# A change to a kernel

A Trainium2 kernel in raw Bass. Each change is traced through the code before it is run; then its result is given, and at the end why.

## The inputs

From the reference program:

~~~python
kernel_name = 'mk_recurrent_d2_jaxref_r8_b9d7a4'
~~~

The reference program's inputs, by name, type and shape:

~~~text
L0_attn_x: float32 [2, 1024, 256]
L0_attn_Wq: float32 [2048, 256]
L0_attn_Wk: float32 [512, 256]
L0_attn_Wv: float32 [512, 256]
L0_attn_Wo: float32 [256, 2048]
L0_ffn_gate_weight: float32 [8, 256]
L0_ffn_gate_up_weights: float32 [8, 352, 256]
L0_ffn_down_weights: float32 [8, 256, 176]
L0_ffn_shared_gate_up: float32 [704, 256]
L0_ffn_shared_down: float32 [256, 352]
L1_attn_W_in: float32 [8224, 256]
L1_attn_W_out: float32 [256, 2048]
L1_attn_gamma: float32 [2048]
L1_attn_beta: float32 [2048]
L1_attn_D: float32 [32, 64]
L1_ffn_wq_gate: int32 [704, 256]
L1_ffn_s_gate: float32 [704]
L1_ffn_wq_up: int32 [704, 256]
L1_ffn_s_up: float32 [704]
L1_ffn_wq_down: int32 [256, 704]
L1_ffn_s_down: float32 [256]
~~~

## The kernel

This version passes the check below. Parts that the changes do not touch are left out, as marked.

~~~python
from contextlib import ExitStack
import numpy as np
import concourse.bass as bass
from concourse import mybir
P = 128
F32 = mybir.dt.float32
F32R = mybir.dt.float32r
I32 = mybir.dt.int32
ALU = mybir.AluOpType
ACT = mybir.ActivationFunctionType
AX = mybir.AxisListType
B = 2
T = 1024
DM = 256
KT = DM // P
NC = T // P
HALF = 512
INNER = 2048
NT = INNER // P
KVH, REP = 4, 4
ROT = REP + 1
QKV = (REP + 2) * P
NE = 8
FE = 176
FG = 2 * FE
G0, G1 = NE // 2 + 1, 2
GRP = G0 + G1
DT = 3
HP = 16
XZBC = 4 * P
EARLY = 3
SH = 32
LN_EPS = 1e-5
DEN_EPS = 1e-6
ZERO_POINT = 128.0
SPLITS = ((0, 0), (0, 1), (1, 0))
PHASES = 7
CONSTS = 7
RAWS = G0 + KVH + G1 + HP
PARTS = 3
def split_ffn0(b, g):
    return b * (RAWS + (PARTS - 1) * KVH) + g
def split_qkv(b, i, part):
    return split_ffn0(b, G0) + PARTS * i + part
def split_ffn1(b, k):
    return split_qkv(b, KVH, 0) + k
def split_ssm(b, h):
    return split_ffn1(b, G1) + h
class Event:
    def __init__(self, sem, credit):
        self.sem, self.credit = sem, credit
    def done(self, n):
        return n + 1 + self.credit
    def free(self, n, depth):
        return n + 1 + self.credit - depth
def following(g, c, steps):
    return (g, c + steps) if c + steps < NC else (g + 1, c + steps - NC)
def build(nc, a):
    with ExitStack() as ctx:
        events = {}
        def event(name, owner, credit=16):
            e = Event(ctx.enter_context(nc.semaphore(name)), credit)
            events.setdefault(owner, []).append(e)
            return e
        def sem(name):
            return ctx.enter_context(nc.semaphore(name))
        def fixed(name, shape, dt=F32):
            return ctx.enter_context(nc.sbuf_tensor(name, shape, dt))
# ... lines 69 to 96 left out
        def group():
            made = ExitStack()
            def shared(name, shape, dt=F32):
                return made.enter_context(nc.sbuf_tensor(name, shape, dt))
            return made, shared
        done, shared = group()
# ... lines 103 to 105 left out
        done, shared = group()
# ... lines 107 to 120 left out
        assert nc.sbuf_base <= y_bytes_end
        done.close()
        ctx.enter_context(nc.sbuf_tensor("y_place", [P, NC * INNER], F32))
        done, shared = group()
        w_qkv = [shared(f"w_qkv_{s}", [P, KT, QKV], F32R) for s in ("hi", "lo")]
        qT = shared("qT", [P, REP, T])
        kT = shared("kT", [P, T])
        k_tok = shared("k_tok", [P, NC, P])
        v_tok = shared("v_tok", [P, NC, P + 1])
        vT = shared("vT", [P, HALF])
        cos = shared("cos", [P, T])
        sin = shared("sin", [P, T])
        ra = shared("ra", [P, 2, HALF])
        rb = shared("rb", [P, 2, HALF])
        mt = shared("mt", [P, 2, REP * P])
        done.close()
        done, shared = group()
        w_in = [[shared(f"w_in_{s}0", [P, KT, XZBC], F32R) for s in ("hi", "lo")]]
        cT = shared("cT", [P, T])
        dec = shared("dec", [P, 2, T])
        lmat = shared("lmat", [P, 2, T])
        pdec = shared("pdec", [P, T])
        xz_x = shared("xz_x", [P, 2, 2 * P])
        d_row = shared("d_row", [P, 2, P])
        ssm_early_end = nc.sbuf_base
        w_in.append([shared(f"w_in_{s}1", [P, KT, XZBC], F32R) for s in ("hi", "lo")])
        bT = shared("bT", [P, T])
        cTp = shared("cTp", [P, T])
        b_tok = shared("b_tok", [P, NC, P])
        sz = shared("sz", [P, 2, P])
        xw = shared("xw", [P, 2, P])
        xd = shared("xd", [P, 2, P])
        yg = shared("yg", [P, 2, P])
        mt1 = shared("mt1", [P, 2, 2, HALF])
        done.close()
        done, shared = group()
        dec_e = shared("dec_e", [SH, T])
        dec_t = shared("dec_t", [SH, T])
        dec_s = shared("dec_s", [SH, T])
        dec_p = shared("dec_p", [SH, T])
        done.close()
        done, shared = group()
        pad = (ssm_early_end - nc.sbuf_base) // 4
        shared("below", [P, pad])
        gu1 = [shared(f"gu1_{s}", [P, KT, 2 * FG], F32R) for s in ("hi", "lo")]
        gu_f = shared("gu_f", [P, KT, 2 * FG])
        s_gu0 = shared("s_gu0", [P, 2 * FG])
        s_dn = shared("s_dn", [P, DM])
        done.close()
        done, shared = group()
        yn = shared("yn", [P, 2, INNER])
        yT = shared("yT", [P, 2, NT, P])
# ... lines 173 to 177 left out
        ps = ctx.enter_context(nc.psum_tensor("ps", [P, 8, 512], F32))
        dec_dram = nc.dram_tensor("dec_dram", (2, SH, T), F32, kind="Internal").ap()
# ... lines 180 to 183 left out
        dec_in, dec_out, d_in = [sem("dec_in0"), sem("dec_in1")], sem("dec_out"), [sem("d_in0"), sem("d_in1")]
# ... lines 185 to 211 left out
        s_loga, s_dec = event("s_loga", "pe"), event("s_dec", "act")
        s_scan = event("s_scan", "dve")
        s_pb, s_pc, s_b, s_c = event("s_pb", "pe"), event("s_pc", "pe"), event("s_b", "act"), event("s_c", "act")
# ... lines 215 to 217 left out
        s_sc, s_mt, s_up, s_st = event("s_sc", "pe"), event("s_mt", "dve"), event("s_up", "pe"), event("s_st", "dve")
# ... lines 219 to 222 left out
        def start(eng, owner):
            for e in events[owner]:
                eng.sem_inc(e.sem, e.credit)
        def end_phase(eng, b, phase):
            eng.drain().then_inc(phase_end, 1)
            eng.wait_ge(phase_end, 4 * (b * PHASES + phase + 1))
        block = ctx.enter_context(nc.Block())
        @block.sync
        def _(sp):
            def weights(n, src, cols):
                sp.wait_ge(w_split.sem, w_split.done(n - 1))
                sp.dma_start(w_raw[:, 0:cols], src).then_inc(w_raw_in, 16)
            def down(slot, src):
                sp.dma_start(dn_raw[:, slot], src).then_inc(dn_in[slot], 16)
            def down_split(b, g):
                sp.wait_ge(dn_lo.sem, dn_lo.done(b * GRP + g))
            def phase_over(b, phase):
                sp.wait_ge(phase_end, 4 * (b * PHASES + phase + 1))
# ... lines 241 to 247 left out
            for b in range(0, B):
# ... lines 249 to 280 left out
                sp.wait_ge(s_prep, 5 * (b + 1))
                sp.dma_start(dec_dram[0], dec_t[:]).then_inc(dec_out, 16)
                sp.dma_start(dec_dram[1], dec_p[:]).then_inc(dec_out, 16)
                sp.wait_ge(dec_out, 32 * (b + 1))
                for h in range(HP):
                    n = b * HP + h
# ... lines 287 to 289 left out
                    for hf in range(2):
                        u = 2 * n + hf
                        toks = slice(hf * HALF, (hf + 1) * HALF)
                        sp.wait_ge(s_scan.sem, s_scan.done(2 * (u - 2) + 1))
                        sp.dma_start(dec[:, :, toks], dec_dram[0, 2 * h:2 * h + 2, toks].partition_broadcast(P)).then_inc(dec_in[hf], 16)
                        sp.wait_ge(s_st.sem, s_st.done(4 * (u - 2) + 3))
                        for k in range(2):
                            sp.dma_start(pdec[64 * k:64 * k + 64, toks],
                                         dec_dram[1, 2 * h + k:2 * h + k + 1, toks].broadcast_to([64, HALF])).then_inc(pdec_in[hf], 16)
                for j in range(NC // 2):
                    sp.wait_ge(o_res.sem, o_res.done((b * 2 + 1) * NC + 2 * j + 1))
# ... lines 301 to 305 left out
        def _(pool):
            start(pool, "pool")
            def split_lo(n, lo, raw, hi):
                pool.wait_ge(w_hi.sem, w_hi.done(n))
                nc.gpsimd.tensor_tensor(lo, raw, hi, ALU.subtract).then_inc(w_split.sem, 1)
            for b in range(0, B):
                pool.wait_ge(init_step, 2)
                nc.gpsimd.memset(gate[:], 0.0)
                nc.gpsimd.memset(hid[:, :, FG:DT * P], 0.0).then_inc(gate_zero.sem, 1)
                raw = w_raw[:, 0:KT * 2 * FG].rearrange("p (k c) -> p k c", k=KT)
                split_lo(split_ffn0(b, 0), gu[0][1][:], raw, gu[0][0][:])
# ... lines 317 to 322 left out
                def qkv_lo(i, part):
                    cols = slice(part * 2 * P, (part + 1) * 2 * P)
                    split_lo(split_qkv(b, i, part), w_qkv[1][:, :, cols], raw[:, :, cols], w_qkv[0][:, :, cols])
# ... lines 326 to 328 left out
                def att_rotate(n, hf, r):
                    step, k = (2 * n + hf) * ROT + r, (hf * ROT + r) % 2
                    pool.wait_ge(a_mul.sem, a_mul.done(step))
                    nc.gpsimd.tensor_tensor(rb[:, k], ra[:, k], rb[:, k], ALU.add).then_inc(a_rot.sem, 1)
                def att_head(i, last):
                    n = b * KVH + i
# ... lines 335 to 339 left out
                                att_rotate(n + hf, 1 - hf, r)
                        if not last and hf == 0:
                            for part in range(1, PARTS):
                                qkv_lo(i + 1, part)
                        if not last:
                            att_rotate(n + 1, hf, 0)
                for r in range(ROT):
                    att_rotate(b * KVH, 0, r)
                att_rotate(b * KVH, 1, 0)
                for i in range(0, KVH - 1):
                    att_head(i, False)
                att_head(KVH - 1, True)
                end_phase(pool, b, 2)
                split_lo(split_ffn1(b, 0), gu1[1][:], gu_f[:], gu1[0][:])
                end_phase(pool, b, 3)
                nc.gpsimd.memset(gate[:], 0.0)
                nc.gpsimd.memset(hid[:, :, FG:DT * P], 0.0).then_inc(gate_zero.sem, 1)
                split_lo(split_ffn1(b, 1), gu[1][1][:], gu_f[:], gu[1][0][:])
                nc.gpsimd.memset(xz_x[:, :, 64:192], 0.0)
                pool.drain().then_inc(own_pool, 1)
                raw = w_raw[:, 0:KT * XZBC].rearrange("p (k c) -> p k c", k=KT)
                split_lo(split_ssm(b, 0), w_in[0][1][:], raw, w_in[0][0][:])
                end_phase(pool, b, 4)
                def ssm_pairs(i, last_pairs):
                    for w in range(2):
                        n = b * HP + 2 * i + w
                        following = w == 0 or not last_pairs
                        for c in range(NC):
                            m, s = n * NC + c, c % 2
                            pool.wait_ge(s_xcopy.sem, s_xcopy.done(m))
                            if c == 0:
                                pool.wait_ge(d_in[w], 16 * (b * (HP // 2) + i + 1))
                            pool.wait_ge(s_yg.sem, s_yg.free(m, 2))
                            nc.gpsimd.tensor_tensor(xd[:, s].rearrange("p (h c) -> p h c", c=64),
                                                    xz_x[:, s, :].rearrange("p (h c) -> p h c", c=64)[:, 0:4:3, :],
                                                    d_row[:, w].rearrange("p (h c) -> p h c", c=64), ALU.mult).then_inc(s_xd.sem, 1)
                            pool.wait_ge(s_sz.sem, s_sz.done(m))
                            pool.wait_ge(s_yg.sem, s_yg.done(m))
                            nc.gpsimd.tensor_tensor(y[:, c, bass.ds((2 * i + w) * P, P)], yg[:, s], sz[:, s], ALU.mult).then_inc(s_out.sem, 1)
                            if following and c < 4:
                                k, half = c // 2, slice(c % 2 * 2 * P, (c % 2 + 1) * 2 * P)
                                if c == 0:
                                    pool.wait_ge(w_hi.sem, w_hi.done(split_ssm(b, 2 * i + w + 1)))
                                ins = nc.gpsimd.tensor_tensor(w_in[1 - w][1][:, k, half], raw[:, k, half], w_in[1 - w][0][:, k, half], ALU.subtract)
                                if c == 3:
# ... lines 385 to 391 left out
        def _(pe):
            start(pe, "pe")
            def three_passes(out, left, right):
                steps = [(k, l, r) for k in range(KT) for l, r in SPLITS]
                for j, (k, l, r) in enumerate(steps):
                    mm = nc.tensor.matmul(out, left(l, k), right(r, k), start=(j == 0), stop=(j == len(steps) - 1))
                return mm
            def ln_transposes(n, s):
                pe.wait_ge(ln_xn.sem, ln_xn.done(n))
                pe.wait_ge(ln_lo.sem, ln_lo.free(n, 2))
                for k in range(KT):
                    mm = nc.tensor.transpose(ps[:, 6 + s, k * P:(k + 1) * P], xn[:, s, k * P:(k + 1) * P], ident4[:, 0:P])
                mm.then_inc(ln_tr.sem, 1)
            def gate_up(b, g, c, weights, split):
                n = (b * GRP + g) * NC + c
                if c == 0:
                    pe.wait_ge(w_hi.sem, w_hi.done(split))
                    pe.wait_ge(w_split.sem, w_split.done(split))
                pe.wait_ge(f_hid.sem, f_hid.done(n - 2))
                for j in range(2):
                    mm = three_passes(ps[:, 2 * (c % 2) + j, 0:FG],
                                      lambda l, k: xnT[l][:, k, c * P:(c + 1) * P],
                                      lambda r, k: weights[r][:, k, j * FG:(j + 1) * FG])
                mm.then_inc(f_gu.sem, 1)
            def hid_turn(b, g, c):
                n = (b * GRP + g) * NC + c
                pe.wait_ge(f_hid.sem, f_hid.done(n))
                pe.wait_ge(f_low.sem, f_low.done(n - 2))
                for t in range(DT):
                    mm = nc.tensor.transpose(ps[:, 4 + c % 2, t * P:(t + 1) * P], hid[:, c % 2, t * P:(t + 1) * P], ident4[:, 0:P])
                mm.then_inc(f_tr.sem, 1)
            def down(b, g, c, slot):
                n = (b * GRP + g) * NC + c
# ... lines 425 to 431 left out
                for j, (t, l, r) in enumerate(steps):
                    mm = nc.tensor.matmul(ps[:, 6 + c % 2, 0:DM], hidT[l][:, c % 2, t * P:(t + 1) * P], dn[slot][r][:, t, :],
                                          start=(j == 0), stop=(j == len(steps) - 1))
                mm.then_inc(f_dn.sem, 1)
            def ffn_group(b, g, slot, weights, split, last=False):
                for c in range(NC):
                    if c + 2 < NC or not last:
                        g2, c2 = following(g, c, 2)
                        gate_up(b, g2, c2, weights[c + 2 >= NC], split + (c + 2 >= NC))
                    if c + 1 < NC or not last:
                        hid_turn(b, *following(g, c, 1))
                    down(b, g, c, slot)
            def out_proj(b, layer):
                def turn(c, s):
                    n = (b * 2 + layer) * NC + c
                    for q in range(4):
                        pe.wait_ge(o_yn.sem, o_yn.done(4 * n + q))
                        pe.wait_ge(o_yT.sem, o_yT.done(4 * n + q - 4))
                        for t in range(4):
                            mm = nc.tensor.transpose(ps[:, q, t * P:(t + 1) * P], yn[:, s, (4 * q + t) * P:(4 * q + t + 1) * P], ident4[:, 0:P])
                        mm.then_inc(o_tr.sem, 1)
                def project(c, s):
                    n = (b * 2 + layer) * NC + c
                    pe.wait_ge(o_yT.sem, o_yT.done(4 * n + 3))
                    pe.wait_ge(o_sg.sem, o_sg.done(n - 2))
                    for t in range(NT):
                        mm = nc.tensor.matmul(ps[:, 4 + s, 0:DM], yT[:, s, t, :], w_out[:, t, :], start=(t == 0), stop=(t == NT - 1))
                    mm.then_inc(o_mm.sem, 1)
                def step(c, s, first=False, last=False):
                    if not last:
                        turn(c + 1, 1 - s)
                    project(c, s)
                    if layer == 0 and not first:
                        ln_transposes((b * 2 + 1) * NC + c - 1, 1 - s)
# ... lines 466 to 476 left out
            for b in range(0, B):
# ... lines 478 to 497 left out
                def att_project(n, i, hf, t):
                    u = 2 * n + hf
                    if hf == 0 and t % 2 == 0:
                        pe.wait_ge(w_hi.sem, w_hi.done(split_qkv(b, i, t // 2)))
                        pe.wait_ge(w_split.sem, w_split.done(split_qkv(b, i, t // 2)))
                    if t == 3:
                        pe.wait_ge(a_vT.sem, a_vT.done(u))
                    else:
                        pe.wait_ge(a_mul.sem, a_mul.done(u * ROT + (-2, -1, 0, None, 1, 2)[t]))
                    three_passes(ps[:, t % 2, :], lambda l, k: w_qkv[l][:, k, t * P:(t + 1) * P],
                                 lambda r, k: xnT[r][:, k, hf * HALF:(hf + 1) * HALF]).then_inc(a_proj.sem, 1)
                def v_turn(n, hf):
                    u = 2 * n + hf
                    pe.wait_ge(a_vT.sem, a_vT.done(u))
                    pe.wait_ge(a_kv.sem, a_kv.done(2 * u - 1))
                    for c in range(4):
                        mm = nc.tensor.transpose(ps[:, 7, c * P:(c + 1) * P], vT[:, c * P:(c + 1) * P], ident4[:, 0:P])
                    mm.then_inc(a_trv.sem, 1)
                def k_turn(n, hf):
                    u = 2 * n + hf
                    pe.wait_ge(a_qk.sem, a_qk.done(u * ROT))
                    pe.wait_ge(a_kv.sem, a_kv.done(2 * u))
                    for c in range(4):
                        mm = nc.tensor.transpose(ps[:, 7, c * P:(c + 1) * P], kT[:, (4 * hf + c) * P:(4 * hf + c + 1) * P], ident4[:, 0:P])
                    mm.then_inc(a_trk.sem, 1)
                def att_score(n, c):
                    m = n * NC + c
                    if c % 4 == 0:
                        pe.wait_ge(a_qk.sem, a_qk.done((2 * n + c // 4) * ROT + ROT - 1))
                    pe.wait_ge(a_mt.sem, a_mt.done(m - 2))
                    nc.tensor.matmul(ps[:, 2 + c % 2, :], kT[:, c * P:(c + 1) * P], qT[:, :, c * P:(c + 1) * P],
                                     start=True, stop=True).then_inc(a_sc.sem, 1)
                def att_update(n, c):
                    m = n * NC + c
                    if c % 4 == 0:
                        pe.wait_ge(a_kv.sem, a_kv.done(2 * (2 * n + c // 4) + 1))
                    if c == NC - 1:
                        return
                    pe.wait_ge(a_st.sem, a_st.done(m - 1))
                    nc.tensor.matmul(ps[:, 6, 0:P + 1], k_tok[:, c, :], v_tok[:, c, :], start=True, stop=True).then_inc(a_up.sem, 1)
                def att_numerator(n, c):
                    m = n * NC + c
                    pe.wait_ge(a_mt.sem, a_mt.done(m))
                    pe.wait_ge(a_st.sem, a_st.done(m - 1))
                    pe.wait_ge(a_out.sem, a_out.done(m - 1))
                    for h in range(REP):
                        out = ps[:, 4 + h // 2, (h % 2) * (P + 1):(h % 2 + 1) * (P + 1)]
                        nc.tensor.matmul(out, mt[:, c % 2, h * P:(h + 1) * P], v_tok[:, c, :], start=True, stop=False)
                        mm = nc.tensor.matmul(out, qT[:, h, c * P:(c + 1) * P], att_state[:, c % 2, :], start=False, stop=True)
                    mm.then_inc(a_nd.sem, 1)
                def att_head(i, last):
                    n = b * KVH + i
# ... lines 550 to 595 left out
                for hf in range(2):
                    mm = three_passes(ps[:, 6 + hf, :], lambda l, k: w_dec[l][:, k, :],
                                      lambda r, k: xnT[r][:, k, hf * HALF:(hf + 1) * HALF])
                mm.then_inc(s_loga.sem, 1)
                gate_up(b, G0, 0, gu1, split_ffn1(b, 0))
                gate_up(b, G0, 1, gu1, split_ffn1(b, 0))
# ... lines 602 to 606 left out
                def ssm_weights(h):
                    pe.wait_ge(w_hi.sem, w_hi.done(split_ssm(b, h)))
                    pe.wait_ge(w_split.sem, w_split.done(split_ssm(b, h)))
                def project_b(u, w, hf):
                    pe.wait_ge(s_btok.sem, s_btok.done(u - 1))
                    three_passes(ps[:, 0, :], lambda l, k: w_in[w][l][:, k, 2 * P:3 * P],
                                 lambda r, k: xnT[r][:, k, hf * HALF:(hf + 1) * HALF]).then_inc(s_pb.sem, 1)
                def project_c(u, w, hf):
                    pe.wait_ge(s_cp.sem, s_cp.done(u - 1))
                    three_passes(ps[:, 1, :], lambda l, k: w_in[w][l][:, k, 3 * P:4 * P],
                                 lambda r, k: xnT[r][:, k, hf * HALF:(hf + 1) * HALF]).then_inc(s_pc.sem, 1)
                def b_turn(u, hf):
                    pe.wait_ge(s_b.sem, s_b.done(u))
                    for c in range(4):
                        mm = nc.tensor.transpose(ps[:, 0, c * P:(c + 1) * P], bT[:, (4 * hf + c) * P:(4 * hf + c + 1) * P], ident4[:, 0:P])
                    mm.then_inc(s_trb.sem, 1)
                def project_xz(m, w, c):
                    pe.wait_ge(s_sz.sem, s_sz.done(m - 2))
                    three_passes(ps[:, 2 + c % 2, 0:2 * P], lambda l, k: xnT[l][:, k, c * P:(c + 1) * P],
                                 lambda r, k: w_in[w][r][:, k, 0:2 * P]).then_inc(s_xz.sem, 1)
                def unit_scores(u, hf):
                    pe.wait_ge(s_c.sem, s_c.done(u))
                    pe.wait_ge(s_b.sem, s_b.done(u))
                    pe.wait_ge(s_mt.sem, s_mt.done(2 * u - 1))
                    for j in range(4):
                        toks = slice((4 * hf + j) * P, (4 * hf + j + 1) * P)
                        for h in range(2):
                            q = slice(64 * h, 64 * h + 64)
                            mm = nc.tensor.matmul(ps[:, 4 + h, j * P:(j + 1) * P], bT[q, toks], cT[q, toks], start=True, stop=True)
                    mm.then_inc(s_sc.sem, 1)
                def ssm_update(u, m, c):
                    if c % 4 == 0:
                        pe.wait_ge(s_btok.sem, s_btok.done(u))
                    if c == NC - 1:
                        return
                    pe.wait_ge(s_xw.sem, s_xw.done(m))
                    pe.wait_ge(s_st.sem, s_st.done(m - 1))
                    nc.tensor.matmul(ps[:, 7, 0:P], b_tok[:, c, :], xw[:, c % 2, :], start=True, stop=True).then_inc(s_up.sem, 1)
                def ssm_outputs(u, m, c):
                    out = ps[:, 6, 0:P]
                    pe.wait_ge(s_xcopy.sem, s_xcopy.done(m))
                    pe.wait_ge(s_yg.sem, s_yg.done(m - 1))
                    for h in range(2):
                        if c % 4 == 0:
                            pe.wait_ge(s_mt.sem, s_mt.done(2 * u + h))
                        nc.tensor.matmul(out, mt1[:, u % 2, h, c % 4 * P:(c % 4 + 1) * P], xz_x[:, c % 2, h * P:(h + 1) * P],
                                         start=(h == 0), stop=False)
                    if c % 4 == 0:
                        pe.wait_ge(s_cp.sem, s_cp.done(u))
                    pe.wait_ge(s_st.sem, s_st.done(m - 1))
                    nc.tensor.matmul(out, cTp[:, c * P:(c + 1) * P], ssm_state[:, c % 2, :], start=False, stop=True).then_inc(s_y.sem, 1)
                def ssm_unit(u):
                    hf = u % 2
                    n, ahead = u // 2 - b * HP, u < 2 * HP * (b + 1) - 1
                    nw, nhf = (n + hf) % 2, 1 - hf
                    for j in range(4):
                        c, m = 4 * hf + j, 4 * u + j
                        if ahead and j == 3:
                            b_turn(u + 1, nhf)
                        if ahead or j < 3:
                            project_xz(m + 1, nw if j == 3 else n % 2, (c + 1) % NC)
                        if ahead and j == 2:
                            unit_scores(u + 1, nhf)
                        ssm_update(u, m, c)
# ... lines 671 to 692 left out
        def _(act):
            start(act, "act")
            def split_hi(hi, raw):
                nc.scalar.activation(hi, raw, ACT.Copy).then_inc(w_hi.sem, 1)
            def ln_std_of(n, slot):
                act.wait_ge(ln_var.sem, ln_var.done(n))
                nc.scalar.activation(ln_sd[:, slot, :], ln_mv[:, slot, 1:2], ACT.Sqrt, bias=eps[:, 0:1]).then_inc(ln_std.sem, 1)
            def ln_hi_of(n, c, s):
                act.wait_ge(ln_tr.sem, ln_tr.done(n))
                nc.scalar.activation(xnT[0][:, :, bass.ds(c * P, P)], ps[:, 6 + s, 0:DM].rearrange("p (k c) -> p k c", k=KT),
                                     ACT.Copy).then_inc(ln_hi.sem, 1)
            def gate_act(b, g, c):
                n = (b * GRP + g) * NC + c
                act.wait_ge(f_gu.sem, f_gu.done(n))
                act.wait_ge(f_hid.sem, f_hid.done(n - 2))
                nc.scalar.activation(silu_g[:, c % 2], ps[:, 2 * (c % 2), 0:FG], ACT.Silu).then_inc(f_silu.sem, 1)
            def hidT_copy(b, g, c):
                n = (b * GRP + g) * NC + c
                act.wait_ge(f_tr.sem, f_tr.done(n))
                act.wait_ge(f_dn.sem, f_dn.done(n - 2))
                nc.scalar.activation(hidT[0][:, c % 2], ps[:, 4 + c % 2, 0:DT * P], ACT.Copy).then_inc(f_hidT.sem, 1)
            def ffn_start(b, g):
                gate_act(b, g, 0)
                gate_act(b, g, 1)
                hidT_copy(b, g, 0)
            def ffn_group(b, g, beside, last=False):
                for c in range(NC):
                    if c + 2 < NC or not last:
                        gate_act(b, *following(g, c, 2))
                    if c + 1 < NC or not last:
                        hidT_copy(b, *following(g, c, 1))
                    if c in beside:
                        beside[c]()
            def down_hi(b, g, slot, source):
                act.wait_ge(f_dn.sem, f_dn.done((b * GRP + g - 2) * NC + NC - 1))
                nc.scalar.activation(dn[slot][0][:], source, ACT.Copy).then_inc(dn_hi.sem, 1)
            def ffn1_down_hi(b, k):
                act.wait_ge(dn_made.sem, dn_made.done(b * G1 + k))
                down_hi(b, G0 + k, k, dn_f[:])
            def gate_silu(b, g):
                act.wait_ge(f_acc.sem, f_acc.done((b * GRP + g) * NC + NC - 1))
                nc.scalar.activation(gate[:], gate[:], ACT.Silu)
            def ffn1_hi(b, k, weights):
                act.wait_ge(f_wf.sem, f_wf.done(b * G1 + k))
                split_hi(weights[0][:], gu_f[:])
            def out_proj(b, layer):
                def inner_std(c, s):
                    act.wait_ge(o_var.sem, o_var.done(b * NC + c))
                    nc.scalar.activation(in_sd[:, s, :], in_mv[:, s, 1:2], ACT.Sqrt, bias=eps[:, 0:1]).then_inc(o_std.sem, 1)
                def turned(c, s, between):
                    n = (b * 2 + layer) * NC + c
                    act.wait_ge(o_mm.sem, o_mm.done(n - 2))
                    for q in range(4):
# ... lines 746 to 748 left out
                        if layer == 0:
                            nc.scalar.activation(yT[:, s, 4 * q:4 * q + 4, :].rearrange("p t c -> p (t c)"), ps[:, q, :],
                                                 ACT.Copy).then_inc(o_yT.sem, 1)
                            continue
                        for t in range(4):
# ... lines 754 to 756 left out
                        ins.then_inc(o_yT.sem, 1)
                def step(c, s, first=False, roots_left=True, last=False):
                    n1 = (b * 2 + 1) * NC + c - 1
                    def root():
                        if layer == 1 and roots_left:
                            inner_std(c + 2, s)
                        if layer == 0 and not first:
                            ln_std_of(n1, 1 - s)
# ... lines 765 to 790 left out
            for b in range(0, B):
                raw = w_raw[:, 0:KT * 2 * FG].rearrange("p (k c) -> p k c", k=KT)
                def prep0(g, slot, loads):
                    def do():
                        act.wait_ge(w_raw_in, 16 * (b * RAWS + g + 1))
                        act.wait_ge(f_gu.sem, f_gu.done((b * GRP + g - 2) * NC + NC - 1))
                        split_hi(gu[slot][0][:], raw)
                        act.wait_ge(dn_in[slot], 16 * (b * (4 - slot) + loads))
                        down_hi(b, g, slot, dn_raw[:, slot])
                    return do
# ... lines 801 to 815 left out
                def qkv_hi(i, part):
                    if part == 0:
                        act.wait_ge(w_raw_in, 16 * (b * RAWS + G0 + i + 1))
                    act.wait_ge(a_proj.sem, a_proj.done((b * KVH + i) * 2 * (REP + 2) - (REP + 1) + 2 * part))
                    cols = slice(part * 2 * P, (part + 1) * 2 * P)
                    split_hi(w_qkv[0][:, :, cols], w_raw[:].rearrange("p (k c) -> p k c", k=KT)[:, :, cols])
                def first_head():
                    for part in range(PARTS):
                        qkv_hi(0, part)
                ffn_group(b, G0 - 1, {1: first_head}, last=True)
                end_phase(act, b, 1)
                def rope_act(n, hf, r):
                    step, k = (2 * n + hf) * ROT + r, (hf * ROT + r) % 2
                    act.wait_ge(a_rot.sem, a_rot.done(step))
                    nc.scalar.activation(ra[:, k], rb[:, k], ACT.Relu, scale=-1.0).then_inc(a_neg.sem, 1)
                    act.wait_ge(a_neg.sem, a_neg.done(step))
                    nc.scalar.activation(ra[:, k], ra[:, k], ACT.Exp, scale=-1.0).then_inc(a_act.sem, 1)
                def v_copy(n, hf):
                    u = 2 * n + hf
                    act.wait_ge(a_proj.sem, a_proj.done(u * (REP + 2) + 1))
                    act.wait_ge(a_trv.sem, a_trv.done(u - 1))
                    nc.scalar.activation(vT[:], ps[:, 1, :], ACT.Copy).then_inc(a_vT.sem, 1)
                def v_tok_copy(n, hf):
                    u = 2 * n + hf
                    act.wait_ge(a_trv.sem, a_trv.done(u))
                    act.wait_ge(a_nd.sem, a_nd.done(4 * u - 5))
                    nc.scalar.activation(v_tok[:, 4 * hf:4 * hf + 4, 0:P], ps[:, 7, :].rearrange("p (c e) -> p c e", e=P), ACT.Copy).then_inc(a_kv.sem, 1)
                def k_tok_copy(n, hf):
                    act.wait_ge(a_trk.sem, a_trk.done(2 * n + hf))
                    nc.scalar.activation(k_tok[:, 4 * hf:4 * hf + 4, :], ps[:, 7, :].rearrange("p (c e) -> p c e", e=P), ACT.Copy).then_inc(a_kv.sem, 1)
                def out_copy(n, i, c):
                    act.wait_ge(a_nd.sem, a_nd.done(n * NC + c))
                    nd = ps[:, 4:6, 0:2 * (P + 1)].rearrange("p b (h e) -> p b h e", e=P + 1)
                    nc.scalar.activation(y[:, c, bass.ds(i * REP * P, REP * P)].rearrange("p (b h e) -> p b h e", b=2, h=2),
                                         nd[:, :, :, 0:P], ACT.Copy)
                    nc.scalar.activation(den[:, c, bass.ds(i * REP, REP)].rearrange("p (b h) -> p b h", b=2),
                                         nd[:, :, :, P], ACT.Copy).then_inc(a_out.sem, 1)
                def att_head(i, last):
                    n = b * KVH + i
# ... lines 855 to 904 left out
                def ssm_prep(h, w):
                    act.wait_ge(w_raw_in, 16 * (b * RAWS + G0 + KVH + G1 + h + 1))
                    act.wait_ge(s_xz.sem, s_xz.done((b * HP + h - 1) * NC - 1))
                    split_hi(w_in[w][0][:], w_raw[:, 0:KT * XZBC].rearrange("p (k c) -> p k c", k=KT))
                def first_pair():
                    act.wait_ge(dec_out, 32 * (b + 1))
                    ssm_prep(0, 0)
                ffn_start(b, G0)
                def second_group():
                    ffn1_hi(b, 1, gu[1])
                    ffn1_down_hi(b, 1)
                ffn_group(b, G0, {1: second_group})
                ffn_group(b, G0 + 1, {1: first_pair}, last=True)
                act.wait_ge(own_pool, b + 1)
                end_phase(act, b, 4)
                def b_copy(u, hf):
                    act.wait_ge(s_pb.sem, s_pb.done(u))
                    act.wait_ge(s_sc.sem, s_sc.done(u - 2))
                    act.wait_ge(s_trb.sem, s_trb.done(u - 2))
                    nc.scalar.activation(bT[:, hf * HALF:(hf + 1) * HALF], ps[:, 0, :], ACT.Copy).then_inc(s_b.sem, 1)
                def c_copy(u, hf):
                    act.wait_ge(s_pc.sem, s_pc.done(u))
                    act.wait_ge(s_sc.sem, s_sc.done(u - 2))
                    nc.scalar.activation(cT[:, hf * HALF:(hf + 1) * HALF], ps[:, 1, :], ACT.Copy).then_inc(s_c.sem, 1)
                def btok_copy(u, hf):
                    act.wait_ge(s_trb.sem, s_trb.done(u))
                    act.wait_ge(s_y.sem, s_y.done(4 * u - 5))
                    nc.scalar.activation(b_tok[:, 4 * hf:4 * hf + 4, :], ps[:, 0, :].rearrange("p (c e) -> p c e", e=P), ACT.Copy).then_inc(s_btok.sem, 1)
                def xz_copy(u, m, c):
                    s = c % 2
                    act.wait_ge(s_xz.sem, s_xz.done(m))
                    act.wait_ge(s_y.sem, s_y.free(m, 2))
                    act.wait_ge(s_xd.sem, s_xd.free(m, 2))
                    nc.scalar.activation(xz_x[:, s, :].rearrange("p (h c) -> p h c", c=64)[:, 0:4:3, :],
                                         ps[:, 2 + s, 0:P].rearrange("p (h c) -> p h c", c=64), ACT.Copy).then_inc(s_xcopy.sem, 1)
                    for h in range(2):
                        if c % 4 == 0:
                            act.wait_ge(s_scan.sem, s_scan.done(2 * u + h))
                        ins = nc.scalar.activation(xw[:, s, 64 * h:64 * h + 64], ps[:, 2 + s, 64 * h:64 * h + 64], ACT.Copy,
                                                   scale=lmat[:, h, (c + 1) * P - 1:(c + 1) * P])
                    ins.then_inc(s_xw.sem, 1)
                    act.wait_ge(s_out.sem, s_out.free(m, 2))
# ... lines 947 to 974 left out
        def _(dve):
            start(dve, "dve")
            def chunk(t, c):
                return t[:, bass.ds(c, 1), :].rearrange("p a d -> p (a d)")
            def ln_stats(n, c, slot, before):
                dve.wait_ge(ln_var.sem, ln_var.done(before))
                nc.vector.bn_stats(ln_st[:, slot, :], chunk(x_res, c)).then_inc(ln_stat.sem, 1)
            def ln_variance(n, slot, before):
                dve.wait_ge(ln_stat.sem, ln_stat.done(n))
                dve.wait_ge(ln_xn.sem, ln_xn.done(before))
                nc.vector.bn_aggr(ln_mv[:, slot, :], ln_st[:, slot, :]).then_inc(ln_var.sem, 1)
            def ln_root(n, slot):
                dve.wait_ge(ln_std.sem, ln_std.done(n))
                nc.vector.reciprocal(ln_rs[:, slot, :], ln_sd[:, slot, :]).then_inc(ln_rstd.sem, 1)
            def ln_norm(n, c, slot, s):
                dve.wait_ge(ln_rstd.sem, ln_rstd.done(n))
                dve.wait_ge(ln_tr.sem, ln_tr.done(n - 2))
                nc.vector.tensor_scalar(xn[:, s, :], chunk(x_res, c), ln_mv[:, slot, 0:1], ln_rs[:, slot, :],
                                        ALU.subtract, ALU.mult).then_inc(ln_xn.sem, 1)
            def ln_low(n, c, s):
                dve.wait_ge(ln_hi.sem, ln_hi.done(n))
                nc.vector.tensor_tensor(xnT[1][:, :, bass.ds(c * P, P)], ps[:, 6 + s, 0:DM].rearrange("p (k c) -> p k c", k=KT),
                                        xnT[0][:, :, bass.ds(c * P, P)], ALU.subtract).then_inc(ln_lo.sem, 1)
# ... lines 998 to 1014 left out
            def hidT_low(b, g, c):
                n = (b * GRP + g) * NC + c
                dve.wait_ge(f_hidT.sem, f_hidT.done(n))
                dve.wait_ge(f_dn.sem, f_dn.done(n - 2))
                nc.vector.tensor_tensor(hidT[1][:, c % 2], ps[:, 4 + c % 2, 0:DT * P], hidT[0][:, c % 2], ALU.subtract).then_inc(f_low.sem, 1)
            def down_low(b, g, slot, source):
                dve.wait_ge(dn_hi.sem, dn_hi.done(b * GRP + g))
                nc.vector.tensor_tensor(dn[slot][1][:], source, dn[slot][0][:], ALU.subtract).then_inc(dn_lo.sem, 1)
            def ffn_start(b, g, experts):
                for c in range(2):
                    hidden(b, g, c, 0, experts)
                hidT_low(b, g, 0)
# ... lines 1027 to 1039 left out
            def dequant_up(b, k, scale):
                dve.wait_ge(w_raw_in, 16 * (b * RAWS + G0 + KVH + k + 1))
                dve.wait_ge(w_split.sem, w_split.done(split_ffn1(b, k) - 1))
                for kk in range(KT):
                    ins = nc.vector.scalar_tensor_tensor(
                        gu_f[:, kk], w_raw[:, kk * 2 * FG:(kk + 1) * 2 * FG].bitcast(I32), ZERO_POINT,
                        scale[:], ALU.subtract, ALU.mult)
                ins.then_inc(f_wf.sem, 1)
            def out_proj(b, layer, normalise, normalise_first):
                def add_gated(c, s):
                    n = (b * 2 + layer) * NC + c
                    dve.wait_ge(o_mm.sem, o_mm.done(n))
                    dve.wait_ge(o_res.sem, o_res.done(n - 2))
                    nc.vector.tensor_tensor(sg[:, s], ps[:, 4 + s, 0:DM], chunk(gate, c), ALU.mult).then_inc(o_sg.sem, 1)
                    dve.wait_ge(o_sg.sem, o_sg.done(n))
                    nc.vector.tensor_tensor(chunk(x_res, c), sg[:, s], chunk(x_res, c), ALU.add).then_inc(o_res.sem, 1)
# ... lines 1056 to 1089 left out
            for b in range(0, B):
# ... lines 1091 to 1108 left out
                def routed(k, ins):
                    ins.then_inc(rt_dve.sem, 1)
                    dve.wait_ge(rt_dve.sem, rt_dve.done(r0 + k))
# ... lines 1112 to 1139 left out
                def rope_mul(n, hf, r):
                    u = 2 * n + hf
                    t, k = (0 if r == 0 else r + 1), (hf * ROT + r) % 2
                    toks = slice(hf * HALF, (hf + 1) * HALF)
                    dve.wait_ge(a_proj.sem, a_proj.done(u * (REP + 2) + t))
                    dve.wait_ge(a_qk.sem, a_qk.done(u * ROT + r - 2))
                    nc.vector.tensor_tensor(ra[:, k], ps[:, t % 2, :], cos[:, toks], ALU.mult)
                    nc.vector.tensor_tensor(rb[0:64, k], ps[64:P, t % 2, :], sin[0:64, toks], ALU.mult)
                    nc.vector.tensor_tensor(rb[64:P, k], ps[0:64, t % 2, :], sin[64:P, toks], ALU.mult).then_inc(a_mul.sem, 1)
                def feature(n, hf, r):
                    u = 2 * n + hf
                    k = (hf * ROT + r) % 2
                    toks = slice(hf * HALF, (hf + 1) * HALF)
                    if r == 0:
                        dve.wait_ge(a_sc.sem, a_sc.done(4 * u - 5))
                    if r == 1:
                        dve.wait_ge(a_nd.sem, a_nd.done(4 * u - 5))
                    dve.wait_ge(a_act.sem, a_act.done(u * ROT + r))
                    dst = kT[:, toks] if r == 0 else qT[:, r - 1, toks]
                    nc.vector.scalar_tensor_tensor(dst, rb[:, k], 0.0, ra[:, k], ALU.max, ALU.add).then_inc(a_qk.sem, 1)
                def mask(n, c):
                    m = n * NC + c
                    dve.wait_ge(a_sc.sem, a_sc.done(m))
                    dve.wait_ge(a_nd.sem, a_nd.done(m - 2))
                    nc.vector.tensor_tensor(mt[:, c % 2].rearrange("p (h t) -> p h t", h=REP), ps[:, 2 + c % 2, :].rearrange("p (h t) -> p h t", h=REP),
                                            causal[:].unsqueeze(1).broadcast_to([P, REP, P]), ALU.mult).then_inc(a_mt.sem, 1)
                def att_next_state(n, c):
                    m = n * NC + c
                    nxt = att_state[:, (c + 1) % 2, :]
                    dve.wait_ge(a_nd.sem, a_nd.done(m - 1))
                    dve.wait_ge(a_st.sem, a_st.done(m - 1))
                    if c == NC - 1:
                        nc.vector.memset(nxt, 0.0).then_inc(a_st.sem, 1)
                        return
                    dve.wait_ge(a_up.sem, a_up.done(n * (NC - 1) + c))
                    nc.vector.tensor_tensor(nxt, ps[:, 6, 0:P + 1], att_state[:, c % 2, :], ALU.add).then_inc(a_st.sem, 1)
# ... lines 1176 to 1219 left out
                def divided(c, s):
                    n = b * 2 * NC + c
                    dve.wait_ge(o_yn.sem, o_yn.done(4 * n - 5))
                    nc.vector.tensor_scalar(rin[:, s, :], chunk(den, c), DEN_EPS, None, ALU.add).then_inc(rin_step, 1)
                    dve.wait_ge(rin_step, 2 * (b * NC + c) + 1)
                    nc.vector.reciprocal(rin2[:, s, :], rin[:, s, :]).then_inc(rin_step, 1)
                    dve.wait_ge(rin_step, 2 * (b * NC + c) + 2)
                    dve.wait_ge(o_tr.sem, o_tr.done(4 * n - 5))
                    for q in range(4):
                        nc.vector.tensor_tensor(yn[:, s, q * HALF:(q + 1) * HALF].rearrange("p (h e) -> p h e", e=P),
                                                chunk(y, c)[:, q * HALF:(q + 1) * HALF].rearrange("p (h e) -> p h e", e=P),
                                                rin2[:, s, 4 * q:4 * q + 4].unsqueeze(2).broadcast_to([P, 4, P]), ALU.mult).then_inc(o_yn.sem, 1)
                out_proj(b, 0, divided, divided)
                end_phase(dve, b, 3)
                def dequant_down(k):
                    dve.wait_ge(dn_in[k], 16 * (b * (4 - k) + 4 - k))
                    dve.wait_ge(dn_lo.sem, dn_lo.done(b * GRP + G0 + k - 1))
                    nc.vector.scalar_tensor_tensor(dn_f[:], dn_raw[:, k].bitcast(I32), ZERO_POINT,
                                                   s_dn[:].unsqueeze(1).broadcast_to([P, DT, DM]), ALU.subtract, ALU.mult).then_inc(dn_made.sem, 1)
                    down_low(b, G0 + k, k, dn_f[:])
                def second_group():
                    dve.wait_ge(scales_in, 16 * (b + 1))
                    dequant_up(b, 1, s_gu1)
                    dequant_down(1)
# ... lines 1244 to 1247 left out
                def decay_prefix():
                    starts = dec_t[:].rearrange("p (c t) -> p c t", t=P)[:, :, 0:1]
                    dve.wait_ge(s_dec.sem, s_dec.done(b))
                    nc.vector.memset(dec_s[:], 0.0).then_inc(s_prep, 1)
                    dve.wait_ge(s_prep, 5 * b + 1)
                    nc.vector.tensor_copy(dec_s[:].rearrange("p (c t) -> p c t", t=P)[:, :, 0:1], starts).then_inc(s_prep, 1)
                    dve.wait_ge(s_prep, 5 * b + 2)
                    nc.vector.memset(starts, 0.0).then_inc(s_prep, 1)
                    dve.wait_ge(s_prep, 5 * b + 3)
                    for hf in range(2):
                        toks = slice(hf * HALF, (hf + 1) * HALF)
                        nc.vector.tensor_tensor_scan(dec_p[:, toks], dec_t[:, toks], dec_s[:, toks], 0.0, ALU.mult, ALU.add).then_inc(s_prep, 1)
                def decay_scan(u, h):
                    hf = u % 2
                    toks = slice(hf * HALF, (hf + 1) * HALF)
                    if h == 0:
                        dve.wait_ge(dec_in[hf], 16 * (u // 2 + 1))
                        dve.wait_ge(s_mt.sem, s_mt.done(2 * (u - 2) + 1))
                        dve.wait_ge(s_xw.sem, s_xw.done(4 * u - 5))
                    nc.vector.tensor_tensor_scan(lmat[:, h, toks], dec[:, h, toks], ident4[:, 0:HALF], 0.0, ALU.mult, ALU.add).then_inc(s_scan.sem, 1)
                def c_decayed(u):
                    hf = u % 2
                    toks = slice(hf * HALF, (hf + 1) * HALF)
                    dve.wait_ge(pdec_in[hf], 32 * (u // 2 + 1))
                    dve.wait_ge(s_c.sem, s_c.done(u))
                    dve.wait_ge(s_y.sem, s_y.done(4 * u - 5))
                    nc.vector.tensor_tensor(cTp[:, toks], ps[:, 1, :], pdec[:, toks], ALU.mult).then_inc(s_cp.sem, 1)
                def decayed_scores(u, h):
                    hf = u % 2
                    if h == 0:
                        dve.wait_ge(s_sc.sem, s_sc.done(u))
                        dve.wait_ge(s_y.sem, s_y.done(4 * u - 5))
                    dve.wait_ge(s_scan.sem, s_scan.done(2 * u + h))
                    nc.vector.tensor_tensor(mt1[:, u % 2, h, :], ps[:, 4 + h, :], lmat[:, h, hf * HALF:(hf + 1) * HALF], ALU.mult).then_inc(s_mt.sem, 1)
                def ssm_next_state(m, c):
                    nxt, cur = (c + 1) % 2, c % 2
                    dve.wait_ge(s_y.sem, s_y.done(m - 1))
                    dve.wait_ge(s_st.sem, s_st.done(m - 1))
                    if c == NC - 1:
                        nc.vector.memset(ssm_state[:, nxt, :], 0.0).then_inc(s_st.sem, 1)
                        return
                    dve.wait_ge(s_up.sem, s_up.done(m // NC * (NC - 1) + c))
                    for h in range(2):
                        q = slice(64 * h, 64 * h + 64)
                        ins = nc.vector.scalar_tensor_tensor(ssm_state[q, nxt, q], ssm_state[q, cur, q], pdec[q, (c + 1) * P - 1:(c + 1) * P],
                                                             ps[q, 7, q], ALU.mult, ALU.add)
                    ins.then_inc(s_st.sem, 1)
                def inner_stats(c, s, q):
                    return nc.vector.bn_stats(in_st[:, s, 6 * q:6 * q + 6], chunk(y, c)[:, q * HALF:(q + 1) * HALF])
                def add_skip(m, c):
                    s = c % 2
                    dve.wait_ge(s_y.sem, s_y.done(m))
                    dve.wait_ge(s_xd.sem, s_xd.done(m))
                    dve.wait_ge(s_out.sem, s_out.free(m, 2))
                    nc.vector.tensor_tensor(yg[:, s], ps[:, 6, 0:P], xd[:, s], ALU.add).then_inc(s_yg.sem, 1)
# ... lines 1303 to 1331 left out
                def normalised(c, s, from_quarter=0):
# ... lines 1333 to 1344 left out
                    for q in range(4):
                        nc.vector.tensor_scalar(yn[:, s, q * HALF:(q + 1) * HALF], chunk(y, c)[:, q * HALF:(q + 1) * HALF],
                                                in_mv[:, s, 0:1], in_rs[:, s, :], ALU.subtract, ALU.mult).then_inc(o_yn.sem, 1)
                out_proj(b, 1, normalised, lambda c, s: normalised(c, s, from_quarter=EARLY))
                end_phase(dve, b, 6)
def launch_arrays(inputs):
    f = {k: np.asarray(v) for k, v in inputs.items()}
    def rows_to_k(w):
        return np.ascontiguousarray(w.T).reshape(-1, P, w.shape[0]).transpose(1, 0, 2)
# ... lines 1354 to 1360 left out
    def groups(gate_up, down):
        gus = np.stack([rows_to_k(x).reshape(P, -1) for x in gate_up])
        dns = np.stack([rows_to_k(np.concatenate([x, np.zeros((DM, DT * P - FG), x.dtype)], 1)).reshape(P, -1) for x in down])
        return gus, dns
# ... lines 1365 to 1375 left out
    W = f["L1_attn_W_in"]
# ... lines 1377 to 1384 left out
    g["ident4"] = np.tile(eye, (1, HALF // P))
    g["causal"] = np.triu(np.ones((P, P), np.float32))
    g["earlier"] = np.tile((np.arange(NE)[None, :] < np.arange(NE)[:, None]).astype(np.float32).reshape(1, -1), (P, 1))
# ... lines 1388 to 1393 left out
def kernel(**inputs):
    import concourse.bacc as bacc
    from concourse.bass_utils import run_bass_kernel_spmd
    nc = bacc.Bacc("TRN2", target_bir_lowering=False, num_devices=1)
    arrays = launch_arrays(inputs)
    aps = {k: nc.dram_tensor(f"in_{k}", v.shape, mybir.dt.from_np(v.dtype), kind="ExternalInput").ap() for k, v in arrays.items()}
    aps["out"] = nc.dram_tensor("out_x", (B, T, DM), F32, kind="ExternalOutput").ap()
    build(nc, aps)
    r = run_bass_kernel_spmd(nc, [{f"in_{k}": v for k, v in arrays.items()}], core_ids=[0])
    return r.results[0]["out_x"]
~~~

## The check

Each version is built for the chip and then run in the instruction-level simulator with its race detector on. The run must end, and the outputs must be finite and agree with the reference within bounds. A version can fail by a data race, a semaphore race, a deadlock, NaN or inf, wrong values, a read of memory that it has not written, or a refusal by the build. The simulator fills memory that was never written with NaN and refuses most reads of bytes that still belong to an earlier tile.

## Change 1, to the kernel above

~~~diff
--- before.py
+++ after.py
@@ -136,7 +136,7 @@
         done.close()
         done, shared = group()
         w_in = [[shared(f"w_in_{s}0", [P, KT, XZBC], F32R) for s in ("hi", "lo")]]
-        cT = shared("cT", [P, T])
+        cTz = shared("cTz", [P, 2, T])
         dec = shared("dec", [P, 2, T])
         lmat = shared("lmat", [P, 2, T])
         pdec = shared("pdec", [P, T])
@@ -151,7 +151,7 @@
         xw = shared("xw", [P, 2, P])
         xd = shared("xd", [P, 2, P])
         yg = shared("yg", [P, 2, P])
-        mt1 = shared("mt1", [P, 2, 2, HALF])
+        mt1 = shared("mt1", [P, 2, 4, 2, P])
         done.close()
         done, shared = group()
         dec_e = shared("dec_e", [SH, T])
@@ -355,6 +355,7 @@
                 nc.gpsimd.memset(gate[:], 0.0)
                 nc.gpsimd.memset(hid[:, :, FG:DT * P], 0.0).then_inc(gate_zero.sem, 1)
                 split_lo(split_ffn1(b, 1), gu[1][1][:], gu_f[:], gu[1][0][:])
+                nc.gpsimd.memset(cTz[:], 0.0)
                 nc.gpsimd.memset(xz_x[:, :, 64:192], 0.0)
                 pool.drain().then_inc(own_pool, 1)
                 raw = w_raw[:, 0:KT * XZBC].rearrange("p (k c) -> p k c", k=KT)
@@ -630,9 +631,7 @@
                     pe.wait_ge(s_mt.sem, s_mt.done(2 * u - 1))
                     for j in range(4):
                         toks = slice((4 * hf + j) * P, (4 * hf + j + 1) * P)
-                        for h in range(2):
-                            q = slice(64 * h, 64 * h + 64)
-                            mm = nc.tensor.matmul(ps[:, 4 + h, j * P:(j + 1) * P], bT[q, toks], cT[q, toks], start=True, stop=True)
+                        mm = nc.tensor.matmul(ps[:, 4 + j // 2, j % 2 * 2 * P:(j % 2 + 1) * 2 * P], bT[:, toks], cTz[:, :, toks], start=True, stop=True)
                     mm.then_inc(s_sc.sem, 1)
                 def ssm_update(u, m, c):
                     if c % 4 == 0:
@@ -646,10 +645,10 @@
                     out = ps[:, 6, 0:P]
                     pe.wait_ge(s_xcopy.sem, s_xcopy.done(m))
                     pe.wait_ge(s_yg.sem, s_yg.done(m - 1))
+                    if c % 2 == 0:
+                        pe.wait_ge(s_mt.sem, s_mt.done(2 * u + c % 4 // 2))
                     for h in range(2):
-                        if c % 4 == 0:
-                            pe.wait_ge(s_mt.sem, s_mt.done(2 * u + h))
-                        nc.tensor.matmul(out, mt1[:, u % 2, h, c % 4 * P:(c % 4 + 1) * P], xz_x[:, c % 2, h * P:(h + 1) * P],
+                        nc.tensor.matmul(out, mt1[:, u % 2, c % 4, h, :], xz_x[:, c % 2, h * P:(h + 1) * P],
                                          start=(h == 0), stop=False)
                     if c % 4 == 0:
                         pe.wait_ge(s_cp.sem, s_cp.done(u))
@@ -925,7 +924,8 @@
                 def c_copy(u, hf):
                     act.wait_ge(s_pc.sem, s_pc.done(u))
                     act.wait_ge(s_sc.sem, s_sc.done(u - 2))
-                    nc.scalar.activation(cT[:, hf * HALF:(hf + 1) * HALF], ps[:, 1, :], ACT.Copy).then_inc(s_c.sem, 1)
+                    nc.scalar.activation(cTz[0:64, 0, hf * HALF:(hf + 1) * HALF], ps[0:64, 1, :], ACT.Copy)
+                    nc.scalar.activation(cTz[64:P, 1, hf * HALF:(hf + 1) * HALF], ps[64:P, 1, :], ACT.Copy).then_inc(s_c.sem, 1)
                 def btok_copy(u, hf):
                     act.wait_ge(s_trb.sem, s_trb.done(u))
                     act.wait_ge(s_y.sem, s_y.done(4 * u - 5))
@@ -1272,13 +1272,15 @@
                     dve.wait_ge(s_c.sem, s_c.done(u))
                     dve.wait_ge(s_y.sem, s_y.done(4 * u - 5))
                     nc.vector.tensor_tensor(cTp[:, toks], ps[:, 1, :], pdec[:, toks], ALU.mult).then_inc(s_cp.sem, 1)
-                def decayed_scores(u, h):
+                def decayed_scores(u, k):
                     hf = u % 2
-                    if h == 0:
+                    if k == 0:
                         dve.wait_ge(s_sc.sem, s_sc.done(u))
                         dve.wait_ge(s_y.sem, s_y.done(4 * u - 5))
-                    dve.wait_ge(s_scan.sem, s_scan.done(2 * u + h))
-                    nc.vector.tensor_tensor(mt1[:, u % 2, h, :], ps[:, 4 + h, :], lmat[:, h, hf * HALF:(hf + 1) * HALF], ALU.mult).then_inc(s_mt.sem, 1)
+                        dve.wait_ge(s_scan.sem, s_scan.done(2 * u + 1))
+                    toks = slice(hf * HALF + 2 * k * P, hf * HALF + (2 * k + 2) * P)
+                    nc.vector.tensor_tensor(mt1[:, u % 2, 2 * k:2 * k + 2], ps[:, 4 + k, :].rearrange("p (c h t) -> p c h t", c=2, h=2),
+                                            lmat[:, :, toks].rearrange("p h (c t) -> p c h t", c=2), ALU.mult).then_inc(s_mt.sem, 1)
                 def ssm_next_state(m, c):
                     nxt, cur = (c + 1) % 2, c % 2
                     dve.wait_ge(s_y.sem, s_y.done(m - 1))
~~~

### Trace

**Step 1. Hunks in order.**
- `cT` [P,T] becomes `cTz` [P,2,T]. This shifts every later buffer of the SSM group, and `ssm_early_end`.
- `mt1` [P,2,2,HALF] becomes [P,2,4,2,P], with the same number of bytes.
- Pool gains `memset(cTz[:], 0.0)` before the `xz_x` memset in phase 4.
- `unit_scores` issues one 128-row matmul per chunk, into banks 4 and 5 (`4 + j // 2`).
- `ssm_outputs` waits on `s_mt` by chunk pair and takes a new `mt1` index.
- `c_copy` becomes two 64-partition activations, with `s_c` on the second.
- `decayed_scores` works per pair of chunks and waits for both scans.

**Step 2. Layout of the SSM group.** Every `group()` opens after the previous `done.close()`, right after `y_place`, so the groups share one base. Bytes per partition from that base, after the change:
- `w_in` hi and lo of slot 0: 2·2·512·4 = 8192, so 0 to 8192.
- `cTz`: 2·1024·4 = 8192, so 8192 to 16384. The old `cT` was 8192 to 12288.
- `dec`: 16384 to 24576 (before: 12288 to 20480).
- `lmat`: 24576 to 32768. `pdec`: 32768 to 36864. `xz_x`: 36864 to 38912. `d_row`: 38912 to 39936.
- `ssm_early_end` = 39936, formerly 35840.

The later part adds 8192 + 3·4096 + 4·1024 + 8192 = 32768, giving 72704. The SBUF total cannot be formed because other allocations are left out; growth is 4096 bytes.

**Step 3. The other groups that share these bytes.** The gate-up group pads to `ssm_early_end`, so `gu1`, `gu_f`, `s_gu0` and `s_dn` begin at 39936, above `cTz`. The pad follows the new value, so this closes.

The decay group has four [SH,T] buffers of 4096 bytes each: `dec_e` 0 to 4096, `dec_t` 4096 to 8192, `dec_s` 8192 to 12288, `dec_p` 12288 to 16384, on partitions 0 to 31. So `cTz` covers all of `dec_s` and all of `dec_p`. Formerly `cT` covered `dec_s` only, and its first writer was `c_copy`, placed after `end_phase(act, b, 4)`.

**Step 4. When are `dec_s` and `dec_p` alive?** DVE defines and calls `decay_prefix` after `end_phase(dve, b, 3)`. It writes `dec_s`, then `dec_p` by two `tensor_tensor_scan` with `s_prep`, reaching 5(b+1). SP then runs `sp.wait_ge(s_prep, 5 * (b + 1))` and `sp.dma_start(dec_dram[1], dec_p[:]).then_inc(dec_out, 16)`. The bytes of `dec_p` are free only once `dec_out` reaches 32(b+1): 32 for b=0, 64 for b=1. The life of both buffers therefore falls inside phase 4.

**Step 5. When does Pool clear `cTz`?** Pool, printed in full here: `end_phase(pool, b, 3)`, memsets of `gate` and `hid`, `split_lo(split_ffn1(b, 1), ...)`, then `nc.gpsimd.memset(cTz[:], 0.0)`. Waits before it: phase 3 over, and `w_hi.done(split_ffn1(b, 1))`. Does either imply that `dec_out` is full?

Phase 3's end does not: DVE reaches it before any `dec_p` write. The `w_hi` increment comes from ACT's `second_group`, `ffn1_hi(b, 1, gu[1])`, which waits `f_wf.done(b * G1 + 1)`, which DVE raises in `dequant_up(b, 1, s_gu1)`. That waits `scales_in`, `w_raw_in` and `w_split`; none is raised by the DMA out of `dec_p`.

The only printed waits on `dec_out` are SP's own and ACT's `first_pair`, `act.wait_ge(dec_out, 32 * (b + 1))`. `first_pair` runs in `ffn_group(b, G0 + 1, {1: first_pair}, last=True)`, after `second_group`. So ACT can release Pool's split, and so the memset, before it ever tests `dec_out`.

**Step 6. Could DVE order cover it?** Suppose `decay_prefix()` is called before `second_group` on DVE (the call site is left out). Then `f_wf` follows the scans' issue, which at best covers the DVE writes of `dec_s` and `dec_p`. It does not cover the DMA read, which starts only after `s_prep` and is finished only at the full count of 16. The Trainium skill's DMA page says a transfer's completion is known only by its full semaphore increment, and Pool does not wait on it. If `decay_prefix()` comes later, the memset is also unordered with the scans themselves.

The scale loads on SP lie in left-out lines. The printed SP order puts the group-1 material before the `s_prep` wait or in the `h` loop; no printed line makes it depend on `dec_out`. The neighbouring `xz_x` memset was harmless there: before the change it sat at 32768 to 34816, clear of the decay buffers. `w_in[0]` is protected by `first_pair`, since Pool's `split_ssm(b, 0)` waits for that `w_hi`, but that wait comes after the new memset.

Finding: Pool's write of `cTz` and the DMA's read of `dec_p`, partitions 0 to 31, bytes 12288 to 16384, are unordered.

**Step 7. `unit_scores`.** For j=0..3 the outputs are bank 4 columns 0:256 and 256:512, then bank 5 likewise. Moving `cTz[:, :, toks]` is 2×128 columns. Head 0 occupies rows 0:64 of plane 0 and zeros fill the rest, so K=128 yields each head's product. Each matmul has start and stop, so nothing accumulates over the cleared bits. The wait `s_mt.done(2 * u - 1)` still covers both banks.

**Step 8. `decayed_scores` and consumers.** k=0 reads bank 4, chunks 0 and 1, as (c,h,t); `lmat[:, :, toks]` of 256 columns is viewed as (c,h,t) too, giving [P,2,2,128] on all sides. `ssm_outputs` at c%4=0 waits `done(2u)`, at 2 waits `done(2u+1)`: pairs match. One PSUM input is legal for VectorE. The new `s_scan.done(2u+1)` at k=0 needs both scans issued earlier on DVE; that call order is in left-out lines, so nothing rests on it.

**Step 9. `c_copy`.** ScalarE is strict FIFO by the skill's PSUM page, and both halves start at legal quadrants (0 and 64). They write disjoint planes, and `s_c` comes from the second. Overwriting waits `s_sc.done(u - 2)`. A stale half from an early increment of `s_c` finds no support: the increment is attached to the last of two in-order engine instructions.

**Step 10. Weighing.** The arithmetic and the indices hold. The widened `cTz` moved onto `dec_p`, and its clear runs in phase 4 with no path from `dec_out`. The race is met in batch 0, before any SSM unit runs. Wrong decay prefixes would follow only on schedules where the memset beats the DMA, so the unordered pair ranks first. The forecast is a data race between the Pool memset and the store of `dec_p`.

Verdict before the run: it fails with a data race (chance of passing: 7 in 100).

### Result

The version failed with a data race.

~~~text
RaceCondition: Single-core race (core 0)
WRITE(dec_s) without proper synchronization with prior op WRITE(cTz) which is Pool instruction #70, but this WRITE is only synchronized with Pool instructions through #69.
Prior Instruction I-784 :  PL Memset out=[dt.float32@cTz_set:[[2048, 128], [1, 2048]]] mode=Const constant=0 
Current Instruction I-22139 : DVE Memset wait:S[s_dec]>=17 out=[dt.float32@dec_s_set:[[1024, 32], [1, 1024]]] mode=Const constant=0  update:S[dec_prefix_step]++1
~~~

## Trying a fix

Steps 5 and 6 found this: Pool instruction #70 is the clear of `cTz`, and DVE's `dec_s` memset, waiting `S[s_dec]>=17` in batch 0, is synchronized only through #69. Pool must wait for `dec_out` before clearing; that count follows every use of `dec_s` and `dec_p`.

~~~diff
--- before.py
+++ after.py
@@ -356,4 +356,5 @@
                 nc.gpsimd.memset(hid[:, :, FG:DT * P], 0.0).then_inc(gate_zero.sem, 1)
                 split_lo(split_ffn1(b, 1), gu[1][1][:], gu_f[:], gu[1][0][:])
+                pool.wait_ge(dec_out, 32 * (b + 1))
                 nc.gpsimd.memset(cTz[:], 0.0)
                 nc.gpsimd.memset(xz_x[:, :, 64:192], 0.0)
~~~

The count of 32 or 64 follows both stores, hence the scans and the `dec_s` memset. Batch 1's increments follow SP's own wait for 32. Pool already needs `dec_out` through `first_pair` before its SSM split, and ACT's printed `own_pool` wait comes after `first_pair`, so no printed cycle appears. The remaining risk is the left-out DVE call order: a score before the second scan would deadlock on `s_scan.done(2 * u + 1)`. A pass is likelier. Chance of passing: 77 in 100.

The patched version passed the check.

The run confirms that the wait removes the reported race and that the left-out calls produce no deadlock; the patched version was not run on a chip. It cures the fault and keeps the whole change. It also holds back the `xz_x` clear, which follows on Pool and needs no such wait; the `cTz` clear could not rightly overlap the decay work. "Pool must wait" is too strong: a clear after `split_lo(split_ssm(b, 0), ...)` would follow `dec_out` through `w_hi`. "Every use" rests partly on left-out lines. Steps 5 and 6 found the missing `dec_out` wait; the pair of instructions comes from the message.

## Why change 1 failed

Engines order only through semaphores, a fact that the Trainium skill's architecture page states.

In the passing kernel `cT` lay over `dec_s` too, but its only printed writer, `c_copy`, came after `end_phase(act, b, 4)`; that protected these bytes.

By the code a chip is exposed as well (not run): a clear before the scans leaves `dec_p` in rows 0:32 of plane 1, which `c_copy` never overwrites, so `unit_scores` picks it up.

The trace in hindsight. The forecast was right, and steps 3 to 5 found the overlap and the missing `dec_out` wait. The reported race is with the `dec_s` memset, not step 10's "store of `dec_p`"; whether that store also races was not run alone, and the patched version orders both.

Step 2, "Every `group()` opens after ... right after `y_place`": two printed `group()` calls precede `y_place`.

Step 7, "zeros fill the rest": not if the clear precedes the scans; plane 1, rows 0:32, then holds `dec_p`.

Step 10, "only on schedules where the memset beats the DMA", holds for the prefixes but misses a second harm: a clear before the `dec_s` writes also beats the DMA and leaves the prefixes right, and the scores go wrong instead.

Step 4's "calls" rests on left-out lines, and so does the SP order that step 6 calls "printed". The first result settles that no order covers the DVE memset.

To carry over. When a buffer that overlays another group's bytes is widened or gets an earlier first write, such as a clear added on another engine, recount the byte ranges and check that this write is ordered, directly or through other waits, after the last use of every buffer that held those bytes before it.
